# A change to a kernel

A Trainium2 kernel in raw Bass for eight cores. Each change is traced through the code before it is run; then its result is given, and at the end why.

## The inputs

From the reference program:

~~~python
kernel_name = 'mk_sandwich_d1_jaxref_1024_9bad88'
def setup_inputs(seed: int = 0):
    np.random.seed(seed)
    _w = jnp.asarray
    def _L0_attn_setup():
        import jax, jax.numpy as jnp
        import numpy as np
        B, S, D = (4, 2048, 1024)
        DK, DV = (1024, 1024)
        key = jax.random.key(seed)
        ks = jax.random.split(key, 5)
        x = jax.random.normal(ks[0], (B, S, D), dtype=jnp.float32)
        scale = 1.0 / np.sqrt(D)
        Wq = jax.random.normal(ks[1], (D, DK), dtype=jnp.float32) * scale
        Wk = jax.random.normal(ks[2], (D, DK), dtype=jnp.float32) * scale
        Wv = jax.random.normal(ks[3], (D, DV), dtype=jnp.float32) * scale
        Wo = jax.random.normal(ks[4], (DV, DV), dtype=jnp.float32) * (1.0 / np.sqrt(DV))
        return {'x': x, 'Wq': Wq, 'Wk': Wk, 'Wv': Wv, 'Wo': Wo}
    _L0_attn_in = _L0_attn_setup()
    def _L0_ffn_setup():
        import jax, jax.numpy as jnp
        import numpy as np
        GROUP = 16
        EPS = 1e-05
        def _dequant(q, scale):
            w = q.astype(jnp.float32) / 7.5 - 1.0
            return w * jnp.repeat(scale, GROUP, axis=1)
        def _qlora_linear(x, q, scale, bias, la, lb):
            w = _dequant(q, scale)
            base = jnp.einsum('btd,od->bto', x, w) + bias
            lora = jnp.einsum('btr,or->bto', jnp.einsum('btd,rd->btr', x, la), lb)
            return base + lora
        def _layernorm(x, g, b):
            mu = jnp.mean(x, axis=-1, keepdims=True)
            var = jnp.mean(jnp.square(x - mu), axis=-1, keepdims=True)
            return (x - mu) * jax.lax.rsqrt(var + EPS) * g + b
        key = jax.random.key(seed)
        ks = jax.random.split(key, 6)
        D, R, B, T = (1024, 32, 8, 4096)
        x = jax.random.normal(ks[0], (B, T, D), dtype=jnp.float32)
        qweights = jax.random.randint(ks[1], (6, D, D), 0, 16, dtype=jnp.int32)
        scales = jax.random.uniform(ks[2], (6, D, D // GROUP), dtype=jnp.float32)
        biases = jax.random.normal(ks[3], (6, D), dtype=jnp.float32) * 0.02
        lora_a = jax.random.normal(ks[4], (6, R, D), dtype=jnp.float32) * 0.02
        lora_b = jax.random.normal(ks[5], (6, D, R), dtype=jnp.float32) * 0.02
        ln_gamma = jnp.ones((3, D), dtype=jnp.float32)
        ln_beta = jnp.zeros((3, D), dtype=jnp.float32)
        return {'x': x, 'qweights': qweights, 'scales': scales, 'biases': biases, 'lora_a': lora_a, 'lora_b': lora_b, 'ln_gamma': ln_gamma, 'ln_beta': ln_beta}
    _L0_ffn_in = _L0_ffn_setup()
    _d = {
        "L0_attn_x": _L0_attn_in["x"],
        "L0_attn_Wq": _L0_attn_in["Wq"],
        "L0_attn_Wk": _L0_attn_in["Wk"],
        "L0_attn_Wv": _L0_attn_in["Wv"],
        "L0_attn_Wo": _L0_attn_in["Wo"],
        "L0_ffn_qweights": _L0_ffn_in["qweights"],
        "L0_ffn_scales": _L0_ffn_in["scales"],
        "L0_ffn_biases": _L0_ffn_in["biases"],
        "L0_ffn_lora_a": _L0_ffn_in["lora_a"],
        "L0_ffn_lora_b": _L0_ffn_in["lora_b"],
        "L0_ffn_ln_gamma": _L0_ffn_in["ln_gamma"],
        "L0_ffn_ln_beta": _L0_ffn_in["ln_beta"],
    }
    _x0 = _d["L0_attn_x"]
    _d["L0_attn_x"] = jax.random.normal(jax.random.fold_in(jax.random.key(seed), 1), (8, 4096, 1024), dtype=_x0.dtype)
    del _x0
    return _d
~~~

## The kernel

This version passes the check below. Parts that the changes do not touch are left out, as marked.

~~~python
import numpy as np
import ml_dtypes
import concourse.bass as bass
import concourse.mybir as mybir
from concourse.bass_utils import run_bass_kernel_spmd
from contextlib import ExitStack
F32 = mybir.dt.float32
BF16 = mybir.dt.bfloat16
I32 = mybir.dt.int32
AF = mybir.ActivationFunctionType
ALU = mybir.AluOpType
AX = mybir.AxisListType
D = 1024
NJ = 8
R = 32
NL = 6
EPS = 1e-5
NEG = -1.0e30
LNEXP = "natural_log_exp_and_others"
GELU = "gelu_and_others"
# ... lines 21 to 27 stand in the diff
    NP = NG // 2
    nc = bass.Bass("TRN2", target_bir_lowering=False)
    x_h = nc.dram_tensor("x", [S, D], F32, kind="ExternalInput").ap()
    wqT_h = nc.dram_tensor("wqT", [D, D], F32, kind="ExternalInput").ap()
    wkT_h = nc.dram_tensor("wkT", [D, D], F32, kind="ExternalInput").ap()
    wvT_h = nc.dram_tensor("wvT", [D, D], F32, kind="ExternalInput").ap()
    wo_h = nc.dram_tensor("wo", [D, D], F32, kind="ExternalInput").ap()
    qwT_h = nc.dram_tensor("qwT", [NL, D, D], I32, kind="ExternalInput").ap()
# ... lines 36 to 44 left out
    out_h = nc.dram_tensor("out", [S, D], F32, kind="ExternalOutput").ap()
# ... lines 46 to 57 left out
    NK = len(tile_of)
    NSTEP = NK + LV + 5
    ends_at = {final[n] + LV: n for n in range(NT)}
    def grp(n):
        return (NT - 1 - n) // 4
    def new_group(s):
# ... lines 64 to 76 stand in the diff
            u += 1
    y = 0
    for tt in range(NT):
# ... lines 80 to 99 left out
    NPQ, NPT = u, y
    def c1(g, b, e):
# ... lines 102 to 107 stand in the diff
        return 80 * g + 32 * b + 16 + 8 * e + m
    def cf(g, e, t):
        return (g * 2 + e) * 4 + t
# ... lines 111 to 117 left out
    EO = OUTER.enter_context
    def sem(name):
        return EO(nc.semaphore(name))
    with OUTER:
# ... lines 122 to 132 stand in the diff
        d_wl = [sem("d_wl%d" % i) for i in range(NL)]
        d_hb = [sem("d_hb%d" % i) for i in range(2)]
        d_xt = [[sem("d_xt%d%d" % (e, i)) for i in range(2)] for e in range(2)]
        d_out = [[sem("d_out%d%d" % (e, i)) for i in range(2)] for e in range(2)]
        v_set, v_bn, v_sa, v_xn, v_pq, v_vp = (sem(n) for n in ("v_set", "v_bn", "v_sa", "v_xn", "v_pq", "v_vp"))
# ... lines 138 to 148 stand in the diff
        maskn = EO(nc.sbuf_tensor("maskn", [128, 128], BF16))
        onesm = EO(nc.sbuf_tensor("onesm", [128, 128], BF16))
        bcol = EO(nc.sbuf_tensor("bcol_sb", [128, NL * NJ], F32))
        gcol = EO(nc.sbuf_tensor("gcol_sb", [128, 3 * NJ], F32))
        tcol = EO(nc.sbuf_tensor("tcol_sb", [128, 3 * NJ], F32))
        b1c = EO(nc.sbuf_tensor("b1c", [128, 3 * NJ], F32))
# ... lines 155 to 163 left out
        rs1 = EO(nc.sbuf_tensor("rs1", [128, 4], F32))
        mr1 = EO(nc.sbuf_tensor("mr1", [128, 4], F32))
# ... lines 166 to 170 left out
        nmw = EO(nc.sbuf_tensor("nmw", [128, 2], F32))
        nmf = EO(nc.sbuf_tensor("nmf", [128, 4], F32))
        mx = EO(nc.sbuf_tensor("mx", [128, NT * NJ], F32))
        nmx = EO(nc.sbuf_tensor("nmx", [128, NT], F32))
        rsum = EO(nc.sbuf_tensor("rsum", [128, NT * NJ], F32))
        def views(*specs):
            made = []
            for group in specs[:-1]:
                with ExitStack() as tmp:
                    made += [tmp.enter_context(nc.sbuf_tensor(nm, [128, ne], ty)) for nm, ne, ty in group]
# ... lines 181 to 194 stand in the diff
        wst, gTA, gTB, qT, pr, ptr, x2n = views(
            [("wst", 4096, F32)], [("gTA", 4096, BF16), ("gTB", 4096, BF16)],
            [("qT", 4096, BF16), ("pr", 2048, BF16), ("ptr", 1024, BF16), ("x2n", 1024, BF16)])
        loB, xtB, xr = views([("loB", 4096, BF16), ("xtB", 2048, F32)], [("xr", 4096, F32)])
        yB = xr
# ... lines 200 to 210 stand in the diff
        AV0 = EO(nc.psum_tensor("AV0", [128, 1024], F32))
        AV1 = EO(nc.psum_tensor("AV1", [128, 1024], F32))
        with ExitStack() as tmp:
            PTf = tmp.enter_context(nc.psum_tensor("PTf", [128, 1024], F32))
        PT0 = EO(nc.psum_tensor("PT0", [128, 1024], BF16))
        PT1 = EO(nc.psum_tensor("PT1", [128, 1024], BF16))
# ... lines 217 to 224 stand in the diff
            return t[:, n % 4:n % 4 + 1]
# ... lines 226 to 229 left out
        def wt(t, j, m):
            return t[:, j * 1024 + m * 128:j * 1024 + (m + 1) * 128]
        def hb(e, j):
            return hTb[e][:].rearrange("p (s j t) -> p j s t", s=4, j=NJ)[:, j]
        def t4(ap):
            return ap.rearrange("p (s t) -> p s t", s=4)
        with nc.Block() as block:
            @block.sync
# ... lines 238 to 250 stand in the diff
                for b in range(3):
                    if b:
                        q.wait_ge(v_b1, b)
                    q.dma_start(out=b1row[:], in_=brow_h[2 * b].broadcast_to([128, 1024])).then_inc(d_b1, 16)
                def load_x(n):
                    i = NT - 1 - n
                    q.dma_start(out=sl(xr, n % 3, 1024),
                                in_=x_h[i * 128:(i + 1) * 128, :]).then_inc(d_xr[n % 3], 16)
# ... lines 259 to 303 left out
                for g in range(NP):
# ... lines 305 to 314 left out
                    if g + 1 < NP:
                        load_h(g + 1, 1)
            @block.gpsimd
# ... lines 318 to 324 stand in the diff
                                .unsqueeze(1).broadcast_to([8, 16, 512])).then_inc(d_sc[h], 16)
                def store_w(k):
                    g.wait_ge(v_ws, k + 1)
# ... lines 328 to 331 left out
                g.wait_ge(p_av, final[3] + 1)
# ... lines 333 to 346 stand in the diff
                        g.tensor_tensor(out=th, in0=th, in1=sl(sct, h, 512), op=ALU.mult).then_inc(g_tw, 1)
                        if k + 1 < NL * NJ:
                            g.wait_ge(g_tw, 3 * k + 2 + h)
# ... lines 350 to 372 stand in the diff
            @block.tensor
            def _(t):
                def pq(u):
                    if u >= 2:
                        t.wait_ge(v_pq, u - 1)
                    return PQ[u % 2]
                def pt(y):
                    if y >= 2:
# ... lines 381 to 391 stand in the diff
                                              rhs=b[:, j * 1024 + h * 512:j * 1024 + (h + 1) * 512],
                                              start=(j == 0), stop=(j == NJ - 1))
                            mm.then_inc(p_pq, 1)
# ... lines 395 to 421 stand in the diff
                                              rhs=wvo[:, j * 1024 + h * 512:j * 1024 + (h + 1) * 512],
                                              start=(j == 0), stop=(j == NJ - 1))
                            mm.then_inc(p_vp, 1)
# ... lines 425 to 494 left out
                def free1(u):
# ... lines 496 to 499 left out
                    gg, r0 = divmod(u - 3, 80)
                    b, r0 = divmod(r0, 32)
                    second, r0 = divmod(r0, 16)
# ... lines 503 to 513 stand in the diff
                    if m == NJ - 1:
                        mm.then_inc(p_var, 1)
                def lin1(g, b, e, before):
                    wl = W[2 * b]
                    t.wait_ge(d_wl[2 * b], 16)
                    if b == 0:
                        t.wait_ge(d_hb[e], 16 * (g + 1))
                        if g and e == 0:
                            t.wait_ge(a_fo, cf(g, 0, 0) - (cf(g, 0, 0) - 3) % 3)
                    for m in range(NJ):
                        u = ring1(g, b, e, m)
# ... lines 525 to 531 stand in the diff
# ... lines 532 to 549 left out
                def last(g, e, before):
                    t.wait_ge(d_wl[5], 16)
                    for ss in range(4):
                        f = cf(g, e, ss)
                        if f >= 3:
                            t.wait_ge(a_fo, f - 2)
                        else:
# ... lines 557 to 563 stand in the diff
                                if ss == 0 and h == 0:
                                    t.wait_ge(a_g, c1(g, 2, e) + j + 1)
                                t.matmul(bank, lhsT=gT[e][:, j * 512 + ss * 128:j * 512 + (ss + 1) * 128],
# ... lines 567 to 590 left out
            def _(v):
# ... lines 592 to 603 left out
                def xnorm(tt):
                    v.wait_ge(a_rs, tt + 1)
                    if tt >= 2:
                        v.wait_ge(p_pt, pt_xa[tt - 2] + 1)
# ... lines 608 to 616 stand in the diff
                        v.wait_ge(d_x[k], 16 * (tt // 4 + 1))
                        x0 = k * 1024
# ... lines 619 to 632 stand in the diff
                                v.wait_ge(p_pq, u + 1)
                                v.tensor_scalar(out=MM[:, m * 1024 + h * 512:m * 1024 + (h + 1) * 512],
                                                in0=PQ[u % 2], scalar1=0.03125, scalar2=None,
# ... lines 636 to 651 left out
                for s in range(NSTEP):
# ... lines 653 to 697 left out
                    if s - 3 in ends_at:
# ... lines 699 to 701 left out
                        if n >= 1:
                            v.wait_ge(p_pt, pt_x2[n - 1] + 1)
                        v.tensor_scalar(out=x2n[:], in0=sl(xr, n % 3, 1024), scalar1=mv2[:, 2 * k:2 * k + 1],
                                        scalar2=col(rs2, n), op0=ALU.subtract, op1=ALU.mult).then_inc(v_x2n, 1)
# ... lines 706 to 712 stand in the diff
                        for h in range(2):
                            u = pq_lw[k, h]
# ... lines 715 to 721 left out
                            else:
                                mm = v.scalar_tensor_tensor(out=wbf[k % 2][:, h * 512:(h + 1) * 512], in0=th,
# ... lines 724 to 726 left out
                        if l % 2 == 0:
                            kc = 8 * (l // 2) + k % NJ
                            v.wait_ge(v_pq, pq_lw[k, 1] + 1)
                            v.tensor_scalar(out=nmw[:, k % 2:k % 2 + 1], in0=wsum[:, 2 * (k % 2):2 * (k % 2) + 1],
# ... lines 731 to 769 stand in the diff
                def row_stats(g, e, ss):
                    f = cf(g, e, ss)
                    k = f % 4
# ... lines 773 to 812 stand in the diff
                def rstd_of(var, bias, dst):
# ... lines 814 to 816 left out
                    a.activation(out=lc, in_=var, func=AF.Ln, bias=bias, scale=1.0).then_inc(a_ln, 1)
                    a.wait_ge(a_ln, n_ln)
                    return a.activation(out=dst, in_=lc, func=AF.Exp, bias=zero[:], scale=-0.5)
# ... lines 820 to 845 stand in the diff
                        a.copy(out=val(k // 4, k % 4, 0), in_=AV[k % 2][:, 0:512]).then_inc(a_vp, 1)
                    if 1 <= tt <= NT:
# ... lines 848 to 855 left out
                for s in range(NSTEP):
# ... lines 857 to 891 left out
                    if s - 4 in ends_at:
                        n = ends_at[s - 4]
                        y = pt_x2[n]
                        a.wait_ge(p_pt, y + 1)
# ... lines 896 to 917 stand in the diff
                    k = c1(g, b, e) // 8
# ... lines 919 to 925 stand in the diff
                    a.wait_ge(a_ln, n_ln)
                    a.activation(out=rstd[e][:], in_=lnv[:], func=AF.Exp, bias=zero[:], scale=-0.5).then_inc(a_rstd, 1)
                    a.preload_act_table_set(GELU)
                def gelu(g, b, e, j):
                    a.wait_ge(v_z, c1(g, b, e) + j + 1)
# ... lines 931 to 980 stand in the diff
# ... lines 981 to 990 left out
    bias = np.ascontiguousarray(L0_ffn_biases, f)
# ... lines 992 to 1008 left out
~~~

## The check

Each version is built for the chip and then run in the instruction-level simulator with its race detector on. The run must end, and the outputs must be finite and agree with the reference within bounds. A version can fail by a data race, a semaphore race, a deadlock, NaN or inf, wrong values, a read of memory that it has not written, or a refusal by the build. The simulator fills memory that was never written with NaN and refuses most reads of bytes that still belong to an earlier tile.

## Change 1, to the kernel above

~~~diff
--- before.py
+++ after.py
@@ -21,7 +21,8 @@
 LE = 8
 LT = 9
 LV = 10
-LA = 8
+LA = 4
+TM = 22
 def build(S):
     NT = S // 128
     NG = S // 512
@@ -64,13 +65,9 @@
         return s < NK and chunk_of[s] == 0 and (NT - 1 - tile_of[s]) % 4 == 3
     PS0 = final[3] + LV + 4
     prep_at = {PS0 + 2 * q: q for q in range(NL * NJ)}
-    pq_wvo, pq_m, pq_qp, pq_qk, pq_lw = {}, {}, {}, {}, {}
+    pq_m, pq_qp, pq_qk, pq_lw = {}, {}, {}, {}
     pt_xa, pt_p, pt_x2 = {}, {}, {}
     u = 0
-    for m in range(3, NJ):
-        for h in range(2):
-            pq_wvo[m, h] = u
-            u += 1
     for m in range(NJ):
         for h in range(2):
             pq_m[m, h] = u
@@ -102,6 +99,10 @@
         return 8 * ((g * 3 + b) * 2 + e)
     def c2(g, b, e):
         return 8 * ((g * 2 + b) * 2 + e)
+    def s1(g, b):
+        return 8 * (g * 3 + b)
+    def s2(g, b):
+        return 8 * (g * 2 + b)
     def ring1(g, b, e, m):
         return 80 * g + 32 * b + 8 * e + m
     def ring2(g, b, e, m):
@@ -122,11 +123,12 @@
         d_const, d_cols = sem("d_const"), sem("d_cols")
         d_x = [sem("d_x%d" % i) for i in range(4)]
         d_w = [sem("d_w%d" % i) for i in range(4)]
+        d_wh = [sem("d_wh%d" % i) for i in range(8)]
         d_b1 = sem("d_b1")
         d_xr = [sem("d_xr%d" % i) for i in range(3)]
         d_x2 = [sem("d_x2%d" % i) for i in range(3)]
         d_h0 = [sem("d_h0%d" % i) for i in range(2)]
-        d_qw = [sem("d_qw%d" % i) for i in range(2)]
+        d_qw = sem("d_qw")
         d_sc = [sem("d_sc%d" % i) for i in range(2)]
         d_lab = sem("d_lab")
         d_ws = [sem("d_ws%d" % i) for i in range(2)]
@@ -138,11 +140,12 @@
         v_b1, v_nm, v_er, v_s1, v_x2, v_s2, v_x2n = (sem(n) for n in (
             "v_b1", "v_nm", "v_er", "v_s1", "v_x2", "v_s2", "v_x2n"))
         v_wv, v_mw, v_ws = (sem(n) for n in ("v_wv", "v_mw", "v_ws"))
-        v_sq, v_z, v_h, v_lo, v_mv, v_s3 = (sem(n) for n in ("v_sq", "v_z", "v_h", "v_lo", "v_mv", "v_s3"))
+        v_y, v_z, v_h, v_lo, v_mv, v_s3, v_o = (sem(n) for n in (
+            "v_y", "v_z", "v_h", "v_lo", "v_mv", "v_s3", "v_o"))
         a_wc, a_ln, a_rs, a_pt, a_vp, a_exp = (sem(n) for n in ("a_wc", "a_ln", "a_rs", "a_pt", "a_vp", "a_exp"))
         a_rs1, a_lnb, a_rs2 = (sem(n) for n in ("a_rs1", "a_lnb", "a_rs2"))
-        a_y, a_rstd, a_g, a_hb, a_fo = (sem(n) for n in ("a_y", "a_rstd", "a_g", "a_hb", "a_fo"))
-        g_tw, g_o = sem("g_tw"), sem("g_o")
+        a_y, a_rstd, a_g, a_hb, a_fo, a_rs3 = (sem(n) for n in ("a_y", "a_rstd", "a_g", "a_hb", "a_fo", "a_rs3"))
+        g_tw, g_sq, g_hb, g_o = (sem(n) for n in ("g_tw", "g_sq", "g_hb", "g_o"))
         p_pq, p_pt, p_vp, p_av = (sem(n) for n in ("p_pq", "p_pt", "p_vp", "p_av"))
         p_wv, p_l1, p_var, p_l2, p_f = (sem(n) for n in ("p_wv", "p_l1", "p_var", "p_l2", "p_f"))
         ident = EO(nc.sbuf_tensor("ident", [128, 128], BF16))
@@ -181,14 +184,15 @@
             return made + [EO(nc.sbuf_tensor(nm, [128, ne], ty)) for nm, ne, ty in specs[-1]]
         hTfA, RK0 = views([("hTfA", 4096, F32)], [("RK0", 8192, BF16)])
         RK = [RK0] + [EO(nc.sbuf_tensor("RK%d" % c, [128, 8192], BF16)) for c in range(1, NG - 1)]
-        hTfB, qwt0, qwt1, sct, wst0, wst1, RK7 = views(
+        hTfB, qwt, tw, sct, wst0, wst1, RK7 = views(
             [("hTfB", 4096, F32)],
-            [("qwt0", 1024, I32), ("qwt1", 1024, I32), ("sct", 1024, F32), ("wst0", 1024, BF16), ("wst1", 1024, BF16)],
+            [("qwt", 1024, I32), ("tw", 1024, F32), ("sct", 1024, F32), ("wst0", 1024, BF16), ("wst1", 1024, BF16)],
             [("RK7", 8192, BF16)])
         RK.append(RK7)
         yA, loA, xtA, MM = views([("yA", 4096, F32)], [("loA", 4096, BF16), ("xtA", 2048, F32)],
                                  [("MM", 8192, BF16)])
-        wvo, wpad, hTbA, hTbB, rsA, SR = views(
+        woh, wvo, wpad, hTbA, hTbB, rsA, SR = views(
+            [("woh", 2048, F32)],
             [("wvo", 8192, BF16), ("wpad", 512, F32)],
             [("hTbA", 4096, BF16), ("hTbB", 4096, BF16), ("rsA", 512, F32)],
             [("SR", 9 * 512, F32)])
@@ -200,11 +204,9 @@
         xn, rsB, lnv, x2nT = views([("xn", 2048, BF16)], [("rsB", 512, F32), ("lnv", 512, F32)],
                                    [("x2nT", 2048, BF16)])
         b1row, lab = views([("b1row", 1024, F32)], [("lab", 2048, BF16)])
-        qwt, wbf = (qwt0, qwt1), (wst0, wst1)
+        wbf = (wst0, wst1)
         W = [RK[NG - 2 - l] for l in range(NL)]
         WVT, WOB, WQT, WKT = RK[4], RK[5], RK[6], RK[7]
-        wdst = (WVT, WOB, WQT, WKT)
-        wsrc = (wvT_h, wo_h, wqT_h, wkT_h)
         hTf, hTb, yS, gT, loS, xt, rstd = ((hTfA, hTfB), (hTbA, hTbB), (yA, yB), (gTA, gTB), (loA, loB),
                                            (xtA, xtB), (rsA, rsB))
         PQf = EO(nc.psum_tensor("PQf", [128, 1024], F32))
@@ -217,8 +219,9 @@
         PT, AV, FP = (PT0, PT1), (AV0, AV1), (AV1, PTf, PQf)
         PQ = (PQf[:, 0:512], PQf[:, 512:1024])
         LIN = (PQ[0], PQ[1], AV0[:, 0:512])
-        SIX = (PQ[0], PQ[1], AV0[:, 0:512], AV0[:, 512:1024], AV1[:, 0:512], AV1[:, 512:1024])
         VAR = AV0[:, 512:1024]
+        EIGHT = (PQ[0], PQ[1], AV0[:, 0:512], AV0[:, 512:1024], AV1[:, 0:512], AV1[:, 512:1024],
+                 PTf[:, 0:512], PTf[:, 512:1024])
         def sl(t, i, n):
             return t[:, i * n:(i + 1) * n]
         def col(t, n):
@@ -238,13 +241,23 @@
             def _(q):
                 q.dma_start(out=ident[:], in_=idb_h).then_inc(d_const, 16)
                 q.dma_start(out=maskn[:], in_=mk_h).then_inc(d_const, 16)
-                for k in range(32):
-                    half, j = divmod(k // 2, NJ)
-                    if k >= 4:
-                        q.wait_ge(a_wc, k - 3)
-                    q.dma_start(out=sl(wst, k % 4, 1024),
-                                in_=wsrc[2 * half + k % 2][j * 128:(j + 1) * 128, :]).then_inc(d_w[k % 4], 16)
-                    if k == 20:
+                for j in range(NJ):
+                    if j >= 4:
+                        q.wait_ge(a_wc, 2 * j - 7)
+                    q.dma_start(out=sl(wst, j % 4, 1024), in_=wvT_h[j * 128:(j + 1) * 128, :]).then_inc(d_w[j % 4], 16)
+                    if j >= 4:
+                        q.wait_ge(a_wc, 2 * j - 6)
+                    q.dma_start(out=sl(woh, j % 4, 512), in_=wo_h[j * 128:(j + 1) * 128, 0:512]).then_inc(d_wh[j % 4], 16)
+                for j in range(NJ):
+                    q.wait_ge(a_wc, 2 * (4 + j // 2) + 1)
+                    q.dma_start(out=sl(wst, j, 512), in_=wo_h[j * 128:(j + 1) * 128, 512:1024]).then_inc(
+                        d_wh[j], 16)
+                for k in range(16):
+                    q.wait_ge(v_xn, k + 4)
+                    q.wait_ge(a_wc, 24 if k < 4 else 24 + k - 3)
+                    q.dma_start(out=sl(wst, k % 4, 1024), in_=(wqT_h, wkT_h)[k % 2][(k // 2) * 128:(k // 2 + 1) * 128, :]
+                                ).then_inc(d_w[k % 4], 16)
+                    if k == 8:
                         q.dma_start(out=bcol[:], in_=bcol_h).then_inc(d_cols, 16)
                         q.dma_start(out=gcol[:], in_=gcol_h).then_inc(d_cols, 16)
                         q.dma_start(out=tcol[:], in_=tcol_h).then_inc(d_cols, 16)
@@ -318,7 +331,7 @@
             def _(g):
                 def load_q(k):
                     l, j = divmod(k, NJ)
-                    g.dma_start(out=qwt[k % 2][:], in_=qwT_h[l, j * 128:(j + 1) * 128, :]).then_inc(d_qw[k % 2], 16)
+                    g.dma_start(out=qwt[:], in_=qwT_h[l, j * 128:(j + 1) * 128, :]).then_inc(d_qw, 16)
                 def load_s(k, h):
                     l, j = divmod(k, NJ)
                     g.dma_start(out=sl(sct, h, 512), in_=scT_h[l, j * 8:(j + 1) * 8, h * 512:(h + 1) * 512]
@@ -333,14 +346,16 @@
                 load_q(0)
                 load_s(0, 0)
                 load_s(0, 1)
-                load_q(1)
                 load_lab(0)
                 for k in range(NL * NJ):
-                    tw = qwt[k % 2][:].bitcast(F32)
-                    g.wait_ge(d_qw[k % 2], 16 * (k // 2 + 1))
-                    g.tensor_scalar(out=tw, in0=qwt[k % 2][:], scalar1=1.0 / 7.5, scalar2=-1.0, op0=ALU.mult,
+                    g.wait_ge(d_qw, 16 * (k + 1))
+                    if k:
+                        g.wait_ge(v_ws, k)
+                    g.tensor_scalar(out=tw[:], in0=qwt[:], scalar1=1.0 / 7.5, scalar2=-1.0, op0=ALU.mult,
                                     op1=ALU.add).then_inc(g_tw, 1)
                     g.wait_ge(g_tw, 3 * k + 1)
+                    if k + 1 < NL * NJ:
+                        load_q(k + 1)
                     for h in range(2):
                         g.wait_ge(d_sc[h], 16 * (k + 1))
                         th = sl(tw, h, 512)
@@ -350,23 +365,62 @@
                             load_s(k + 1, h)
                     if k:
                         store_w(k - 1)
-                        if k + 1 < NL * NJ:
-                            load_q(k + 1)
                     if k % NJ == NJ - 1 and k + 1 < NL * NJ:
                         g.wait_ge(p_pq, pq_lw[k, 1] + 1)
                         load_lab(k // NJ + 1)
                 store_w(NL * NJ - 1)
+                def square(gg, b, e, m):
+                    if e == 0:
+                        g.wait_ge(a_y, s1(gg, b) + m + 1)
+                    else:
+                        g.wait_ge(v_y, s1(gg, b) + m + 1)
+                    if m == 0:
+                        if b:
+                            g.wait_ge(p_l2, c2(gg, b - 1, e) + 8)
+                        elif gg:
+                            g.wait_ge(p_f, cf(gg - 1, e, 3) + 1)
+                        else:
+                            g.wait_ge(a_pt, NPT)
+                            g.wait_ge(p_av, NK)
+                            g.wait_ge(p_pt, NPT)
+                    ya = sl(yS[e], m, 512)
+                    g.tensor_tensor(out=sl(gT[e], m, 512), in0=ya, in1=ya, op=ALU.mult).then_inc(g_sq, 1)
+                def round_h(gg, b, m):
+                    g.wait_ge(v_h, c2(gg, b, 0) + m + 1)
+                    g.tensor_copy(out=hb(0, m), in_=t4(sl(hTf[0], m, 512))).then_inc(g_hb, 1)
+                def store_out(gg, e, t):
+                    row0 = (NG - 1 - 2 * gg - e) * 512 + t * 128
+                    g.dma_start(out=out_h[row0:row0 + 128, :],
+                                in_=sl(xt[e], t % 2, 1024)).then_inc(d_out[e][t % 2], 16)
                 for gg in range(NP):
-                    for e in range(2):
-                        for t in range(4):
-                            row0 = (NG - 1 - 2 * gg - e) * 512 + t * 128
-                            f = cf(gg, e, t)
-                            dst = sl(xt[e], t % 2, 1024)
-                            g.wait_ge(a_fo, f + 1)
-                            g.wait_ge(d_xt[e][t % 2], 16 * (2 * gg + t // 2 + 1))
-                            g.tensor_tensor(out=dst, in0=sl(hTf[e], t, 1024), in1=dst, op=ALU.add).then_inc(g_o, 1)
-                            g.wait_ge(g_o, f + 1)
-                            g.dma_start(out=out_h[row0:row0 + 128, :], in_=dst).then_inc(d_out[e][t % 2], 16)
+                    for b in range(3):
+                        for m in range(NJ):
+                            square(gg, b, 0, m)
+                            if m == 1 and b == 0 and gg:
+                                g.wait_ge(v_o, 8 * gg)
+                                store_out(gg - 1, 1, 3)
+                        for m in range(NJ):
+                            square(gg, b, 1, m)
+                        if b < 2:
+                            for m in range(NJ):
+                                round_h(gg, b, m)
+                    for t in range(4):
+                        f = cf(gg, 0, t)
+                        row = sl(hTf[0], t, 1024)
+                        dst = sl(xt[0], t % 2, 1024)
+                        g.wait_ge(a_rs3, f + 1)
+                        g.tensor_scalar(out=row, in0=row, scalar1=rs1[:, f % 4:f % 4 + 1],
+                                        scalar2=mr1[:, f % 4:f % 4 + 1], op0=ALU.mult, op1=ALU.add).then_inc(g_o, 1)
+                        g.wait_ge(g_o, 8 * gg + 2 * t + 1)
+                        g.wait_ge(d_xt[0][t % 2], 16 * (2 * gg + t // 2 + 1))
+                        g.tensor_tensor(out=dst, in0=row, in1=dst, op=ALU.add).then_inc(g_o, 1)
+                        g.wait_ge(g_o, 8 * gg + 2 * t + 2)
+                        store_out(gg, 0, t)
+                    for t in range(3):
+                        g.wait_ge(v_o, 8 * gg + 2 * t + 2)
+                        store_out(gg, 1, t)
+                g.wait_ge(v_o, 8 * NP)
+                store_out(NP - 1, 1, 3)
                 for e in range(2):
                     for i in range(2):
                         g.wait_ge(d_out[e][i], 16 * 2 * NP)
@@ -381,11 +435,8 @@
                         t.wait_ge(a_pt, y - 1)
                     return PT[y % 2]
                 def product(a, b, places):
-                    t.wait_ge(v_wv, 2)
                     for m in range(NJ):
                         for h in range(2):
-                            if (m, h) not in places:
-                                continue
                             bank = pq(places[m, h])
                             for j in range(NJ):
                                 mm = t.matmul(bank, lhsT=wt(a, j, m),
@@ -395,27 +446,29 @@
                 t.wait_ge(d_const, 32)
                 for j in range(NJ):
                     t.wait_ge(a_wc, 2 * j + 2)
-                    for o in range(6):
-                        mm = t.matmul(SIX[o], lhsT=wt(WVT, j, o // 2),
-                                      rhs=WOB[:, j * 1024 + (o % 2) * 512:j * 1024 + (o % 2 + 1) * 512],
+                    for m in range(NJ):
+                        mm = t.matmul(EIGHT[m], lhsT=wt(WVT, j, m), rhs=WOB[:, j * 1024:j * 1024 + 512],
                                       start=(j == 0), stop=(j == NJ - 1))
                         if j == NJ - 1:
                             mm.then_inc(p_wv, 1)
+                t.wait_ge(a_wc, 24)
+                for m in range(NJ):
+                    t.wait_ge(v_wv, m + 1)
+                    for j in range(NJ):
+                        mm = t.matmul(EIGHT[m], lhsT=wt(WVT, j, m), rhs=WOB[:, j * 1024 + 512:j * 1024 + 1024],
+                                      start=(j == 0), stop=(j == NJ - 1))
+                    mm.then_inc(p_wv, 1)
+                t.wait_ge(v_wv, 16)
                 for tt in range(NT + LA):
-                    if tt == LA:
-                        product(WVT, WOB, pq_wvo)
-                    if tt == 2 * LA:
-                        t.wait_ge(a_wc, 32)
+                    if tt == TM:
+                        t.wait_ge(a_wc, 40)
                         product(WQT, WKT, pq_m)
                     if tt >= LA:
                         k = tt - LA
                         t.wait_ge(a_pt, pt_xa[k] + 1)
-                        t.wait_ge(v_pq, pq_wvo[NJ - 1, 1] + 1)
                         for h in range(2):
                             if k >= 2:
                                 t.wait_ge((a_vp, v_vp)[h], k - 1)
-                            else:
-                                t.wait_ge(v_wv, 6)
                             for j in range(NJ):
                                 mm = t.matmul(AV[k % 2][:, h * 512:(h + 1) * 512],
                                               lhsT=RK[k // 4][:, j * 512 + (k % 4) * 128:j * 512 + (k % 4 + 1) * 128],
@@ -503,11 +556,13 @@
                     e, m = divmod(r0, 8)
                     if second:
                         t.wait_ge(v_h, c2(gg, b, e) + m + 1)
+                    elif e == 0:
+                        t.wait_ge(a_y, s1(gg, b) + m + 1)
                     else:
-                        t.wait_ge(a_y, c1(gg, b, e) + m + 1)
+                        t.wait_ge(v_y, s1(gg, b) + m + 1)
                 def variance(g, b, e, m):
                     k = c1(g, b, e)
-                    t.wait_ge(v_sq, k + m + 1)
+                    t.wait_ge(g_sq, k + m + 1)
                     if m == 0 and k:
                         t.wait_ge(a_ln, ln_before(g, b, e))
                     mm = t.matmul(VAR, lhsT=onesm[:], rhs=sl(gT[e], m, 512), start=(m == 0), stop=(m == NJ - 1))
@@ -525,7 +580,7 @@
                         free1(u)
                         for j in range(NJ):
                             if b and m == 0:
-                                t.wait_ge(a_hb, c2(g, b - 1, e) + j + 1)
+                                t.wait_ge((g_hb, a_hb)[e], s2(g, b - 1) + j + 1)
                             mm = t.matmul(LIN[u % 3], lhsT=wt(wl, j, m), rhs=hb(e, j),
                                           start=(j == 0), stop=(j == NJ - 1))
                         mm.then_inc(p_l1, 1)
@@ -557,7 +612,7 @@
                             t.wait_ge(a_pt, NPT)
                             t.wait_ge(a_lnb, NT)
                         if f % 3 == 2:
-                            t.wait_ge(a_y, c1(g, 2, 1) + 8)
+                            t.wait_ge(v_y, s1(g, 2) + 8)
                         for h in range(2):
                             bank = FP[f % 3][:, h * 512:(h + 1) * 512]
                             for j in range(NJ):
@@ -608,9 +663,11 @@
                     k = tt % 4
                     v.tensor_scalar(out=sl(xn, tt % 2, 1024), in0=sl(xr, k, 1024), scalar1=mva[:, 2 * k:2 * k + 1],
                                     scalar2=col(rsa, tt), op0=ALU.subtract, op1=ALU.mult).then_inc(v_xn, 1)
-                for o in range(6):
+                for o in range(16):
+                    h, m = divmod(o, 8)
                     v.wait_ge(p_wv, o + 1)
-                    v.tensor_copy(out=wvo[:, o * 512:(o + 1) * 512], in_=SIX[o]).then_inc(v_wv, 1)
+                    v.tensor_copy(out=wvo[:, m * 1024 + h * 512:m * 1024 + (h + 1) * 512],
+                                  in_=EIGHT[m]).then_inc(v_wv, 1)
                 for tt in range(NT + LA):
                     if tt < NT:
                         k = tt % 4
@@ -619,14 +676,7 @@
                         stats(tt, xr[:, x0:x0 + 512], xr[:, x0 + 512:x0 + 1024], mva).then_inc(v_sa, 1)
                     if 1 <= tt <= NT:
                         xnorm(tt - 1)
-                    if tt == LA:
-                        for m in range(3, NJ):
-                            for h in range(2):
-                                u = pq_wvo[m, h]
-                                v.wait_ge(p_pq, u + 1)
-                                v.tensor_copy(out=wvo[:, m * 1024 + h * 512:m * 1024 + (h + 1) * 512],
-                                              in_=PQ[u % 2]).then_inc(v_pq, 1)
-                    if tt == 2 * LA:
+                    if tt == TM:
                         for m in range(NJ):
                             for h in range(2):
                                 u = pq_m[m, h]
@@ -706,7 +756,6 @@
                     if s in prep_at:
                         k = prep_at[s]
                         l = k // NJ
-                        tw = qwt[k % 2][:].bitcast(F32)
                         v.wait_ge(g_tw, 3 * k + 3)
                         if k >= 2:
                             v.wait_ge(d_ws[k % 2], 16 * (k // 2))
@@ -731,39 +780,47 @@
                                             scalar1=wsum[:, 2 * (k % 2) + 1:2 * (k % 2) + 2], scalar2=-1.0 / 1024.0,
                                             op0=ALU.add, op1=ALU.mult).then_inc(v_mw, 1)
                             v.wait_ge(v_mw, kc + 1)
-                            v.tensor_scalar(out=wbf[k % 2][:], in0=tw, scalar1=nmw[:, k % 2:k % 2 + 1], scalar2=None,
+                            v.tensor_scalar(out=wbf[k % 2][:], in0=tw[:], scalar1=nmw[:, k % 2:k % 2 + 1], scalar2=None,
                                             op0=ALU.add).then_inc(v_ws, 1)
                         else:
                             v.wait_ge(v_pq, pq_lw[k, 1] + 1)
                             v.memset(nmw[:, k % 2:k % 2 + 1], 0.0).then_inc(v_ws, 1)
-                def square(g, b, e, m):
-                    v.wait_ge(a_y, c1(g, b, e) + m + 1)
-                    if m == 0:
-                        if b:
-                            v.wait_ge(p_l2, c2(g, b - 1, e) + 8)
-                        elif g:
-                            v.wait_ge(p_f, cf(g - 1, e, 3) + 1)
+                def take(g, b, m):
+                    u = ring1(g, b, 1, m)
+                    v.wait_ge(p_l1, c1(g, b, 1) + m + 1)
+                    if b == 0 and m == 0:
+                        if g:
+                            v.wait_ge(p_f, cf(g - 1, 1, 3) + 1)
+                            for i in range(2):
+                                v.wait_ge(d_out[1][i], 16 * 2 * g)
                         else:
-                            v.wait_ge(a_pt, NPT)
-                            v.wait_ge(p_av, NK)
-                            v.wait_ge(p_pt, NPT)
-                    ya = sl(yS[e], m, 512)
-                    v.tensor_tensor(out=sl(gT[e], m, 512), in0=ya, in1=ya, op=ALU.mult).then_inc(v_sq, 1)
+                            for i in range(3):
+                                v.wait_ge(d_x2[i], 16 * ((NT - 1 - i) // 3 + 1))
+                            v.wait_ge(v_x2n, NT)
+                            v.wait_ge(v_b1, 6)
+                    v.tensor_scalar(out=sl(yS[1], m, 512), in0=LIN[u % 3], scalar1=b1c[:, b * NJ + m:b * NJ + m + 1],
+                                    scalar2=None, op0=ALU.add).then_inc(v_y, 1)
                 def scaled(g, b, e, j):
                     ya = sl(yS[e], j, 512)
                     v.wait_ge(a_rstd, c1(g, b, e) // 8 + 1)
+                    v.wait_ge(g_sq, c1(g, b, e) + 8)
+                    if e == 1:
+                        v.wait_ge(v_y, s1(g, b) + 8)
                     v.tensor_tensor(out=ya, in0=ya, in1=rstd[e][:], op=ALU.mult).then_inc(v_z, 1)
                 def update(g, b, e, m):
                     u = ring2(g, b, e, m)
                     v.wait_ge(p_l2, c2(g, b, e) + m + 1)
                     dst = t4(sl(hTf[e], m, 512))
                     if b == 0 and m == 0 and g:
-                        v.wait_ge(g_o, cf(g - 1, e, 3) + 1)
+                        if e == 0:
+                            v.wait_ge(g_o, 8 * g)
+                        else:
+                            v.wait_ge(v_o, 8 * g)
                     v.scalar_tensor_tensor(out=dst, in0=t4(LIN[u % 3]), scalar=bcol[:, (2 * b + 1) * NJ + m:(2 * b + 1) * NJ + m + 1],
                                            in1=(hb(e, m) if b == 0 else dst), op0=ALU.add, op1=ALU.add).then_inc(v_h, 1)
                 def rest(g, e, j):
                     v.wait_ge(a_g, c1(g, 2, e) + j // 2 + 1)
-                    v.wait_ge(a_hb, c2(g, 1, e) + j + 1)
+                    v.wait_ge((g_hb, a_hb)[e], s2(g, 1) + j + 1)
                     v.scalar_tensor_tensor(out=t4(sl(loS[e], j, 512)), in0=t4(sl(hTf[e], j, 512)),
                                            scalar=bcol[:, 5 * NJ + j:5 * NJ + j + 1], in1=hb(e, j),
                                            op0=ALU.add, op1=ALU.subtract).then_inc(v_lo, 1)
@@ -773,40 +830,54 @@
                     bank = FP[f % 3]
                     v.wait_ge(p_f, f + 1)
                     if f >= 4:
-                        v.wait_ge(a_fo, f - 3)
+                        v.wait_ge(a_rs3, f - 3)
                     stats(f, bank[:, 0:512], bank[:, 512:1024], mv2).then_inc(v_mv, 1)
                     v.wait_ge(v_mv, f + 1)
                     v.tensor_scalar(out=col(nmf, f), in0=mv2[:, 2 * k:2 * k + 1], scalar1=-1.0, scalar2=None,
                                     op0=ALU.mult).then_inc(v_s3, 1)
-                share = (0, 0, 1, 2, 1, 2, 1, 1)
-                def scale_some(g, b, e, m):
-                    j0 = sum(share[:m])
-                    for j in range(j0, j0 + share[m]):
-                        scaled(g, b, e, j)
+                def row_out(g, t):
+                    f = cf(g, 1, t)
+                    row = sl(hTf[1], t, 1024)
+                    dst = sl(xt[1], t % 2, 1024)
+                    v.wait_ge(a_rs3, f + 1)
+                    v.tensor_scalar(out=row, in0=row, scalar1=col(rs1, f), scalar2=col(mr1, f), op0=ALU.mult,
+                                    op1=ALU.add).then_inc(v_o, 1)
+                    v.wait_ge(v_o, 8 * g + 2 * t + 1)
+                    v.wait_ge(d_xt[1][t % 2], 16 * (2 * g + t // 2 + 1))
+                    v.tensor_tensor(out=dst, in0=row, in1=dst, op=ALU.add).then_inc(v_o, 1)
                 for g in range(NP):
                     for b in range(3):
+                        if b == 0 and g:
+                            row_out(g - 1, 3)
                         for m in range(NJ):
-                            square(g, b, 0, m)
-                        for m in range(NJ):
-                            square(g, b, 1, m)
-                            scale_some(g, b, 0, m)
+                            take(g, b, m)
+                            if 1 <= m < 5:
+                                scaled(g, b, 0, 2 * m - 2)
+                                scaled(g, b, 0, 2 * m - 1)
+                            if b == 2 and m >= 5:
+                                for j in range(3 * m - 15, min(3 * m - 12, NJ)):
+                                    rest(g, 0, j)
                         if b < 2:
                             for m in range(NJ):
                                 update(g, b, 0, m)
-                                scale_some(g, b, 1, m)
+                                if 1 <= m < 5:
+                                    scaled(g, b, 1, 2 * m - 2)
+                                    scaled(g, b, 1, 2 * m - 1)
                             for m in range(NJ):
                                 update(g, b, 1, m)
                         else:
-                            for j in range(NJ):
-                                rest(g, 0, j)
+                            row_stats(g, 0, 0)
                             for j in range(NJ):
                                 scaled(g, b, 1, j)
-                            for ss in range(4):
+                            for ss in range(1, 4):
                                 row_stats(g, 0, ss)
-                                rest(g, 1, 2 * ss)
-                                rest(g, 1, 2 * ss + 1)
-                            for ss in range(4):
+                                for j in range(3 * ss - 3, min(3 * ss, NJ)):
+                                    rest(g, 1, j)
+                            row_stats(g, 1, 0)
+                            for ss in range(1, 4):
                                 row_stats(g, 1, ss)
+                                row_out(g, ss - 1)
+                row_out(NP - 1, 3)
             @block.scalar
             def _(a):
                 n_ln = 0
@@ -820,26 +891,33 @@
                 def load_x(tt):
                     k = tt % 4
                     a.dma_start(out=sl(xr, k, 1024), in_=x_h[tt * 128:(tt + 1) * 128, :]).then_inc(d_x[k], 16)
-                def cast(k):
-                    half, j = divmod(k // 2, NJ)
-                    a.wait_ge(d_w[k % 4], 16 * (k // 4 + 1))
-                    a.copy(out=sl(wdst[2 * half + k % 2], j, 1024), in_=sl(wst, k % 4, 1024)).then_inc(a_wc, 1)
+                def cast_v(j):
+                    a.wait_ge(d_w[j % 4], 16 * (j // 4 + 1))
+                    a.copy(out=sl(WVT, j, 1024), in_=sl(wst, j % 4, 1024)).then_inc(a_wc, 1)
+                    a.wait_ge(d_wh[j % 4], 16 * (j // 4 + 1))
+                    a.copy(out=WOB[:, j * 1024:j * 1024 + 512], in_=sl(woh, j % 4, 512)).then_inc(a_wc, 1)
+                def cast_o(j):
+                    a.wait_ge(d_wh[j], 48 if j < 4 else 16)
+                    a.copy(out=WOB[:, j * 1024 + 512:j * 1024 + 1024], in_=sl(wst, j, 512)).then_inc(a_wc, 1)
+                def cast_qk(k):
+                    a.wait_ge(d_w[k % 4], 16 * (k // 4 + 3))
+                    a.copy(out=sl((WQT, WKT)[k % 2], k // 2, 1024), in_=sl(wst, k % 4, 1024)).then_inc(a_wc, 1)
                 a.preload_act_table_set(LNEXP)
-                for k in range(12):
-                    cast(k)
-                for tt in range(4):
-                    load_x(tt)
-                for k in range(12, 16):
-                    cast(k)
+                for j in range(NJ):
+                    cast_v(j)
+                for j in range(NJ):
+                    cast_o(j)
+                    if j == 3:
+                        for tt in range(4):
+                            load_x(tt)
                 a.wait_ge(v_set, 1)
                 for tt in range(NT + LA):
                     if tt < NT:
                         k = tt % 4
                         a.wait_ge(v_sa, tt + 1)
                         rstd_of(mva[:, 2 * k + 1:2 * k + 2], epst[:], col(rsa, tt)).then_inc(a_rs, 1)
-                    if tt < 8:
-                        cast(2 * tt + 16)
-                        cast(2 * tt + 17)
+                    if 5 <= tt < 21:
+                        cast_qk(tt - 5)
                     if tt >= LA:
                         k = tt - LA
                         a.wait_ge(p_vp, 2 * k + 1)
@@ -896,22 +974,18 @@
                         if n >= 2:
                             a.wait_ge(d_h0[n % 2], 16 * (n // 2))
                         a.copy(out=sl(x2nT, n % 2, 1024), in_=PT[y % 2][:]).then_inc(a_pt, 1)
-                def take(g, b, e, m):
-                    u = ring1(g, b, e, m)
-                    a.wait_ge(p_l1, c1(g, b, e) + m + 1)
+                def take(g, b, m):
+                    u = ring1(g, b, 0, m)
+                    a.wait_ge(p_l1, c1(g, b, 0) + m + 1)
                     if b == 0 and m == 0:
                         if g:
-                            a.wait_ge(p_f, cf(g - 1, e, 3) + 1)
+                            a.wait_ge(p_f, cf(g - 1, 0, 3) + 1)
                             for i in range(2):
-                                a.wait_ge(d_out[e][i], 16 * 2 * g)
-                        elif e == 0:
+                                a.wait_ge(d_out[0][i], 16 * 2 * g)
+                        else:
                             a.wait_ge(v_b1, 6)
                             a.wait_ge(p_pq, NPQ)
-                        else:
-                            a.wait_ge(v_x2n, NT)
-                            for i in range(3):
-                                a.wait_ge(d_x2[i], 16 * ((NT - 1 - i) // 3 + 1))
-                    a.activation(out=sl(yS[e], m, 512), in_=LIN[u % 3], func=AF.Identity,
+                    a.activation(out=sl(yS[0], m, 512), in_=LIN[u % 3], func=AF.Identity,
                                  bias=b1c[:, b * NJ + m:b * NJ + m + 1], scale=1.0).then_inc(a_y, 1)
                 def deviation(g, b, e):
                     nonlocal n_ln
@@ -919,7 +993,6 @@
                     if k == 0:
                         for i in range(2):
                             a.wait_ge(d_h0[i], 16 * (NT // 2))
-                    a.preload_act_table_set(LNEXP)
                     a.wait_ge(p_var, k + 1)
                     a.activation(out=lnv[:], in_=VAR, func=AF.Ln, bias=epst[:], scale=1.0).then_inc(a_ln, 1)
                     n_ln += 1
@@ -931,50 +1004,59 @@
                     a.activation(out=sl(gT[e], j, 512), in_=sl(yS[e], j, 512), func=AF.Gelu,
                                  scale=gcol[:, b * NJ + j:b * NJ + j + 1],
                                  bias=tcol[:, b * NJ + j:b * NJ + j + 1]).then_inc(a_g, 1)
-                def round_h(g, b, e, m):
-                    a.wait_ge(v_h, c2(g, b, e) + m + 1)
-                    a.copy(out=hb(e, m), in_=t4(sl(hTf[e], m, 512))).then_inc(a_hb, 1)
-                def row_out(g, e, ss):
+                def round_h(g, b, m):
+                    a.wait_ge(v_h, c2(g, b, 1) + m + 1)
+                    a.copy(out=hb(1, m), in_=t4(sl(hTf[1], m, 512))).then_inc(a_hb, 1)
+                def row_take(g, e, ss):
+                    f = cf(g, e, ss)
+                    a.wait_ge(p_f, f + 1)
+                    a.wait_ge(v_mv, f + 1)
+                    a.wait_ge(v_lo, 8 * (2 * g + e) + 8)
+                    a.copy(out=sl(hTf[e], ss, 1024), in_=FP[f % 3][:]).then_inc(a_fo, 1)
+                def row_rstd(g, e, ss):
                     f = cf(g, e, ss)
                     k = f % 4
                     a.wait_ge(v_s3, f + 1)
+                    if f >= 4:
+                        if e == 0:
+                            a.wait_ge(v_o, 8 * (g - 1) + 2 * ss + 1)
+                        else:
+                            a.wait_ge(g_o, 8 * g + 2 * ss + 1)
                     rstd_of(mv2[:, 2 * k + 1:2 * k + 2], epst[:], col(rs1, f)).then_inc(a_rs1, 1)
-                    a.wait_ge(a_rs1, NT + 2 * f + 1)
-                    a.activation(out=col(mr1, f), in_=col(nmf, f), func=AF.Copy, scale=col(rs1, f)).then_inc(a_rs1, 1)
-                    a.wait_ge(a_rs1, NT + 2 * f + 2)
-                    a.wait_ge(v_lo, 8 * (2 * g + e) + 8)
-                    a.activation(out=sl(hTf[e], ss, 1024), in_=FP[f % 3][:], func=AF.Identity,
-                                 scale=col(rs1, f), bias=col(mr1, f)).then_inc(a_fo, 1)
-                share = (0, 0, 1, 2, 1, 2, 1, 1)
-                def gelu_some(g, b, e, m):
-                    j0 = sum(share[:m])
-                    for j in range(j0, j0 + share[m]):
-                        gelu(g, b, e, j)
+                    a.wait_ge(a_rs1, NT + f + 1)
+                    a.activation(out=col(mr1, f), in_=col(nmf, f), func=AF.Copy, scale=col(rs1, f)).then_inc(a_rs3, 1)
                 for g in range(NP):
                     for b in range(3):
                         for m in range(NJ):
-                            take(g, b, 0, m)
-                        for m in range(NJ):
-                            take(g, b, 1, m)
-                            if m == 1:
-                                deviation(g, b, 0)
-                            gelu_some(g, b, 0, m)
+                            take(g, b, m)
+                        a.preload_act_table_set(LNEXP)
+                        deviation(g, b, 0)
+                        for j in range(NJ):
+                            gelu(g, b, 0, j)
+                        a.preload_act_table_set(LNEXP)
+                        deviation(g, b, 1)
                         if b < 2:
-                            for m in range(NJ):
-                                round_h(g, b, 0, m)
-                                if m == 1:
-                                    deviation(g, b, 1)
-                                gelu_some(g, b, 1, m)
-                            for m in range(NJ):
-                                round_h(g, b, 1, m)
-                        else:
-                            deviation(g, b, 1)
                             for j in range(NJ):
                                 gelu(g, b, 1, j)
+                            for m in range(NJ):
+                                round_h(g, b, m)
+                        else:
+                            row_take(g, 0, 0)
+                            for j in range(4):
+                                gelu(g, b, 1, j)
+                            row_take(g, 0, 1)
+                            for j in range(4, NJ):
+                                gelu(g, b, 1, j)
+                            row_take(g, 0, 2)
                             a.preload_act_table_set(LNEXP)
-                            for e in range(2):
-                                for ss in range(4):
-                                    row_out(g, e, ss)
+                            row_rstd(g, 0, 0)
+                            row_rstd(g, 0, 1)
+                            row_take(g, 0, 3)
+                            row_rstd(g, 0, 2)
+                            row_rstd(g, 0, 3)
+                            for ss in range(4):
+                                row_take(g, 1, ss)
+                                row_rstd(g, 1, ss)
     return nc
 def _cols(v):
     k = v.shape[0]
~~~

### Trace

1. Hunks in order.
- Constants: `LA` 8→4, `TM = 22` new. `pq_wvo` removed; `s1`, `s2` added.
- Semaphores: `d_wh[0..7]` new, `d_qw` single; `v_y`, `v_o`, `a_rs3`, `g_sq`, `g_hb` new; `v_sq` gone.
- SBUF: `qwt0/qwt1` become `qwt` and `tw`; `woh` (2048 F32) is laid over `wvo`. PSUM: `SIX` becomes `EIGHT`, adding `PTf`.
- sync: three weight loops through `wst`, `woh`, `d_w`, `d_wh`.
- gpsimd: one-deep `qwt`, then squares, `round_h` for e=0, output rows for e=0 and all stores.
- tensor: the product into `wvo` in two halves over eight banks; M at `TM`; new waits.
- vector: sixteen `wvo` copies, `take` for e=1, `row_out` for e=1.
- scalar: `cast_v`, `cast_o`, `cast_qk`, `take` for e=0, `row_take`, `row_rstd`.

2. Space. The `hTfB` group's second layer is 4096+4096+4096+2048+2048 = 16384 bytes, as before. `woh` takes 8192 bytes under the 16384 of `wvo`. Neither group grows.

3. `EIGHT` is eight 512-column fp32 slices, each 2 KiB, one bank. In the first half eight groups are open at once, each in its own bank, so no group clears another's bits (the Trainium skill's PSUM page sets that region at one bank). The second half waits `v_wv, m + 1` before it reuses bank m. PT0/PT1 overlay PTf, and transposes follow `t.wait_ge(v_wv, 16)` in queue order. That use closes.

4. Does a `wvo` copy overwrite `woh` too early? Copy o=0 waits for `p_wv` 1, which needs the j=7 pass after `a_wc` 16. All eight `woh` casts have then finished. It is closed by `t.wait_ge(a_wc, 2 * j + 2)`.

5. Slots in the first sync loop. j=4 into `wst` slot 0 waits `a_wc` 1, which is cast_v(0)'s first copy. j=4 into `woh` slot 0 waits `a_wc` 2, its second copy. j=7 waits 7 and 8. The bytes are free each time. On `d_wh[0]`, load j=0 gives 16 and was awaited before `a_wc` 2, so load j=4 (16→32) starts with the first fully consumed.

6. Slots in the second sync loop. j=0 and 1 fill the 512-wide halves of `wst` slot 0 after `a_wc` 9; j=2 and 3 after 11; j=4,5 after 13; j=6,7 after 15. The value 9 is cast_v(4)'s first copy, so the `wst` bytes are free.

7. Do the increments on `d_wh[j]` keep apart? The third load on `d_wh[0]` is issued after `q.wait_ge(a_wc, 2 * (4 + j // 2) + 1)` = 9. Scalar at that point has done the `WVT` copy of cast_v(4) and stands before `a.wait_ge(d_wh[j % 4], 16 * (j // 4 + 1))` = 32 on `d_wh[0]`. Nothing before `a_wc` 9 waits for the `woh` load j=4: `a_wc` 9 depends on `d_w[0]` ≥ 32 only. So that load and the new one can both be in flight with the wait for 32 still open.

8. Could queue order rescue it? Both DMAs come from sync. The DMA page of the Trainium skill says that completion is not FIFO per issuing engine, and that two in-flight DMAs sharing one semaphore can let a wait for 16·(k+1) pass before DMA k has fully landed. Here 16 + increments of two loads can make 32 while part of `woh` slot 0 is stale. Then `a.copy(out=WOB[:, j * 1024:j * 1024 + 512], in_=sl(woh, j % 4, 512))` would read a row that is still being written.

9. The other indices. j=1: gate `a_wc` 9, while the wait for 32 on `d_wh[1]` is in cast_v(5), after `a_wc` 11. j=2: gate 11, wait in cast_v(6), after 13. j=3: gate 11, wait in cast_v(7), after 15. All four are unordered, and for j=1 to 3 the gap is larger. j=4..7 use `d_wh[4..7]`, with a single load each, and are sound. This is a fault: an increment towards 48 that is not ordered behind the wait for 32.

10. `d_w` in the third loop: k=0..3 wait `a_wc` 24, past every cast_v wait for 32, and then give 48. k=4 waits 25, which is cast_qk(0), already past 48. Formula `16 * (k // 4 + 3)` agrees: 48, 96 at k=12. The `v_xn, k + 4` gate is made at vector tt=k+4, one trip ahead of cast_qk at tt=k+5. M waits `a_wc` 40 = 16+8+16 at tt=22, after cast_qk(15) at tt=20. No cycle shows in the printed lines.

11. `d_qw`: load k+1 follows `g_tw` 3k+1, itself after the wait for 16(k+1), so one load is in flight. `tw` is rewritten only after `v_ws` k, which follows the vector reads of block k-1. That closes.

12. Blocks. `g_sq` counts in `c1` order: gpsimd runs g, b, e, m. `scaled` waits `c1 + 8` of it, so y is squared before it is scaled in place. `a_y` and `v_y` each count 8 per (g, b), matching `s1`. `hTb` is split: `(g_hb, a_hb)[e]` with `s2`, each made once per (g, b, m). GpSimd touches no PSUM: its operands are `yS`, `gT`, `hTf`, `hTb`, `rs1`, `mr1`, `xt`.

13. Output rows. `row_take` waits `v_mv` before its own copy, so a bank is freed by `a_fo` after both readers. `row_rstd` for f≥4 waits for the previous reader of the same `rs1` column: f=4 (g=0, e=1, ss=0) waits `g_o` 1; f=8 waits `v_o` 1. `a_rs1` reaches NT+f+1 with one increment per row. `v_o` reaches 8 per g, the last pair in the next trip or after the loop. The tensor order around `last` is left out in part, and nothing printed contradicts it.

14. Weighing. The block phase, `EIGHT` and `tw` hold on the printed lines. The fault stands at the very start, on `d_wh[0..3]`: the missing order is static, so a race detector can meet it on any schedule. The stale read of `woh` follows from the same wait, but the cause is the semaphore whose value 32 two different loads can reach. A semaphore race is the expected first failure, with a data race on `woh` second.

Verdict before the run: it fails with a semaphore race (chance of passing: 9 in 100).

### Result

The version failed with a semaphore race.

~~~text
SemaphoreRace: SP (I-73) increments semaphore 110:d_wh0 from 32 to 48 and is not ordered after Activation (I-16421)'s wait for it >= 32, which can be met by SP (I-59) (incremented it to 32) and also by this update: on hardware the wait may pass after either.
~~~

## Trying a fix

Steps 7 to 9 of the trace found it. SP (I-59) is the load j=4 that brings `d_wh0` to 32, and SP (I-73) the third load, 32 to 48; Activation (I-16421) is the wait in cast_v(4). A repair must gate load j behind `a_wc` 2j+10, for all of `d_wh[0..3]`.

~~~diff
--- before.py
+++ after.py
@@ -250,5 +250,5 @@
                     q.dma_start(out=sl(woh, j % 4, 512), in_=wo_h[j * 128:(j + 1) * 128, 0:512]).then_inc(d_wh[j % 4], 16)
                 for j in range(NJ):
-                    q.wait_ge(a_wc, 2 * (4 + j // 2) + 1)
+                    q.wait_ge(a_wc, min(2 * j + 10, 16))
                     q.dma_start(out=sl(wst, j, 512), in_=wo_h[j * 128:(j + 1) * 128, 512:1024]).then_inc(
                         d_wh[j], 16)
~~~

The gates become 10, 12, 14, 16 and then 16. Each of the first four is the second copy of cast_v(4+j), issued after its wait for 32 on `d_wh[j]`. All are at least the old gates, so the `wst` bytes stay free. No cast_v needs a load of this loop, so no cycle arises. The remaining risk is a second fault in the rewritten block phase, whose tensor order is partly left out. Chance of passing: 66 in 100.

The patched version passed the check.

The pass bears out the cause, and the patch cures it: the loads j=0 to 3 of the second loop now follow the open waits. The sentence before the patch, "A repair must gate load j behind `a_wc` 2j+10", is too strong; a semaphore of their own for these loads would do too, and so would a wait on sync for `d_wh[j]` >= 32 before the load, which orders it after the increments that the open wait counts. For j=4 to 7 the old gates 13 and 15 sufficed; 16 adds no order there, since sync has already waited for it at j=3. Given up is some overlap of the second-half `wo_h` loads with the last `cast_v` copies. The patched version was not run on a chip.

## Why change 1 failed

The deciding rule: an update that could also meet a wait must be ordered after it, or after the increments that the wait counted. The gate `a_wc` 9 gave neither order. Before the change, load k waited for `a_wc` k-3, the copy of `cast(k-4)`, which stood behind the wait on the same semaphore. One gate thus guarded slot and count. On a chip, `cast_v(4)` could copy part of `woh` slot 0 stale (not run).

The trace in hindsight. Steps 7 and 8 decided it, and step 9 has the other indices right; these steps hold. The message names only `d_wh0`; the other three follow from the printed gates, and the patch mends all four. The second fault named, a data race on `woh`, came from the same wait, and the patched version does not have it. Its pass bears out, for the checker, steps 10 to 13, whose lines the patch left unchanged. Step 11's vector reads of `tw` and step 13's starting count of `a_rs1` rest partly on left-out lines.

To carry over. When a change adds another DMA load to a semaphore already in use, check that the new load is ordered after the wait for the earlier load's count on that semaphore, or after the increments which that wait counts; the release of the destination buffer alone need not give either order.
